# A change to a kernel

A Trainium2 kernel in raw Bass. Each change is traced through the code before it is run; then its result is given, and at the end why.

## The inputs

From the reference program:

~~~python
kernel_name = 'mk_xattn_ffn_d2_seqx_r8_b9f777'
~~~

The reference program's inputs, by name, type and shape:

~~~text
x: float32 [4, 256, 128]
ctx_1024: float32 [4, 256, 128]
L0_xattn_w_cq: float32 [128]
L0_xattn_b_cq: float32 []
L0_xattn_w_c: float32 [128]
L0_xattn_b_c: float32 []
L0_xattn_w_q: float32 [128]
L0_xattn_b_q: float32 []
L0_xattn_W_l: float32 [128, 512]
L0_xattn_b_l: float32 [128]
L0_ffn_Wg: float32 [128, 8]
L0_ffn_W1: float32 [8, 128, 256]
L0_ffn_W2: float32 [8, 128, 256]
L0_ffn_W3: float32 [8, 256, 128]
L1_xattn_W_q: float32 [128, 128]
L1_xattn_W_k: float32 [128, 128]
L1_xattn_W_v: float32 [128, 128]
L1_xattn_W_o: float32 [128, 128]
L1_xattn_b_o: float32 [128]
L1_ffn_kernel: bfloat16 [128, 128]
L1_ffn_input_scale: float32 [1]
L1_ffn_kernel_scale: float32 [1]
L1_ffn_bias: bfloat16 [128]
~~~

## The kernel

This version passes the check below. Parts that the changes do not touch are left out, as marked.

~~~python
import concourse.bass as bass
from concourse import mybir
from contextlib import ExitStack
P = 128
BATCH, SEQ = 4, 256
TOK = BATCH * SEQ
NT = TOK // P
TPB = SEQ // P
HALF = TOK // 2
TPH = NT // 2
E, HID = 8, 256
HB = HID // P
HALVES = ((0, TPH), (TPH, NT))
CHUNKS = ((0, TPH), (TPH, NT - TPB), (NT - TPB, NT))
UNITS = 2 * E
HEADS, HD = 16, 8
HPG = 4
G = HEADS // HPG
QUAD = 32
SHIFT_ROW = 24
EPS = 1e-5
ATT_SCALE = HD ** -0.5
C_AQ, C_AK, C_ONE, C_IOTA, C_ID = 0, 1, 2, 3, 3 + E
N_CONST = C_ID + P
S_WCQ, S_WQ, S_WC, S_B, S_SIN, S_SK, N_SMALL = 0, 1, 2, 3, 6, 7, 8
def build(nc, x_d, ctx_d, ctxT_d, small_d, const_d, wl_d, bl_d, wg_d, w12_d, w3_d,
          wq_d, wk_d, wv_d, wo_d, bo_d, fk_d, fb_d, rw_d, out_d):
    fp32, r32 = mybir.dt.float32, mybir.dt.float32r
    bf16, fp16 = mybir.dt.bfloat16, mybir.dt.float16
    i32, u32 = mybir.dt.int32, mybir.dt.uint32
    ALU = mybir.AluOpType
    ACT = mybir.ActivationFunctionType
    AX = mybir.AxisListType
    stack = ExitStack()
    with stack:
        def sb(name, shape, dt=fp32):
            return stack.enter_context(nc.sbuf_tensor(name, shape, dt))
        def sem(name):
            return stack.enter_context(nc.semaphore(name))
        def plain(ap):
            return ap.bitcast(fp32)
        const = sb("const", [P, N_CONST])
        small = sb("small", [P, N_SMALL])
        ident = const[:, C_ID:C_ID + P]
        ident16 = sb("ident16", [P, P], bf16)
        expo = sb("expo", [P, NT])
# ... lines 47 to 53 left out
        WX = 2 * HID + HB * P
# ... lines 55 to 106 left out
        hids = sb("hids", [P, 2, 2, HB, HALF], r32)
        vall = sb("vall", [P, NT, P])
        vones = sb("vones", [P, TPB, HEADS, QUAD])
        wx_flat = wx[:, :, :, :].rearrange("p e s c -> p (e s c)")
        km = wx_flat[:, 0:G * HPG * SEQ].rearrange("p (g h k) -> p g h k", g=G, h=HPG)
        qs, qa = (wx_flat[:, (G * HPG + G * n) * SEQ:(G * HPG + G * (n + 1)) * SEQ]
                  .rearrange("p (g q) -> p g q", g=G) for n in range(2))
        N_PROBS = HPG * TPB * SEQ
        probs = raw[:, 0:2 * N_PROBS].rearrange("p (u h k q) -> p u h k q", u=2, h=HPG, k=TPB)
        rest = raw[:, 2 * N_PROBS:]
        ks = rest[:, 0:2 * SEQ].rearrange("p (u k) -> p u k", u=2)
        hiQ = rest[:, 2 * SEQ:3 * SEQ]
        hiK = rest[:, 3 * SEQ:4 * SEQ]
        os_ = rest[:, 4 * SEQ:(4 + G) * SEQ].rearrange("p (g q) -> p g q", g=G)
        negm = sb("negm", [P, 2, TPB, P])
        den = sb("den", [P, TPB, G, HPG])
        ao = sb("ao", [P, TPB, P])
        aoT = sb("aoT", [P, SEQ])
        rs = sb("rs", [P, 3])
        f16, xq = (cpT[:, n * HALF:(n + 1) * HALF].bitcast(bf16) for n in range(2))
        xqT, fovf = ctxT[:, 0:HALF].bitcast(bf16), ctxT[:, HALF:TOK].bitcast(fp16)
        vflat = vall[:, :, :].rearrange("p t d -> p (t d)")
        yb, yz = (vflat[:, n * HALF:(n + 1) * HALF].bitcast(bf16) for n in range(2))
        fv = ccT
        fe = attT[:, 0:2, :, :].rearrange("p a b c -> p (a b c)")
        fq = attT[:, 2:4, :, :].rearrange("p a b c -> p (a b c)")
        kq = sb("kq", [P, P], bf16)
        kovf = sb("kovf", [P, P], fp16)
        kv, ke, kr = (bl[:, :], wv[:, :], wl[:, 0, :])
        res = cT[:, :].rearrange("p (t d) -> p t d", t=NT)
        lone = {i: stack.enter_context(nc.psum_tensor(f"bank{i}", [P, 512], fp32)) for i in (0, 1, 2, 7)}
        pair = [stack.enter_context(nc.psum_tensor(f"banks{i}{i + 1}", [P, 1024], fp32)) for i in (3, 5)]
        bk = [lone[i] if i in lone else pair[(i - 3) // 2][:, 512 * ((i - 3) % 2):512 * ((i - 3) % 2 + 1)]
              for i in range(8)]
        names = """ld_x ld_ctx ld_par ld_w ld_att stored
          setup ident16_s v_zero km_zero w12_hi w12_lo w3_hi w3_lo ctx_hi ctx_lo wqk_hi wqk_lo wg_hi wg_lo v_ps v_ev bl_added bo_added
          st1 ag1 ve1 rs1 ln1 st2 ag2 ve2 rs2 ln2 st3 ag3 ve3 rs3 ln3 st4 ag4 ve4 rs4 ln4
          cT_ps cT_ev cpT_ev cw_ps s_ps s_max s_exp s_rinv s_norm aT_ps aT_ev c2q_ps c2q_ev cc_ev
          bsum_s cv_s row_ps row_max row_exp row_inv bcol_ps bcol_ev q2c_ps q2c_ev w14_s z_ps z_add
          xT_ps xT_hi xT_lo logit_ps logit_ev top_s topi_s gap_s gap_exp route_s
          w12_in0 w12_in1 w3_in0 w3_in1 rwT_ps rwT_ev rw_out rwb0 rwb1 uv_ps tanh_s gate_s hid_s hid_hi hid_lo y_ps y_w y_acc accT_ps moe_s
          x3T_ps x3T_hi x3T_lo proj_ps q_hi k_hi qs_s ks_s km_act km_dve s1_ps s1_max mT_ps qa_s s2_ps p_s
          v_s pv_ps o_ev oT_ps den_s ao_s aoT_ps aoT_ev wo_ps x3_s
          rs_s fv_s q_s ovf_s f_s xq_s fT_ps fT_ev f_ps y_s yz_s out_s""".split()
        S = {n: sem(n) for n in names}
        block = stack.enter_context(nc.Block())
        @block.sync
        def _(sp):
            sp.dma_start(xs[:, :, :], x_d).then_inc(S["ld_x"], 16)
            sp.dma_start(ctxT[:, :], ctxT_d).then_inc(S["ld_ctx"], 16)
            sp.dma_start(ctx[:, :, :], ctx_d).then_inc(S["ld_ctx"], 16)
            sp.dma_start(wl[:, :, :], wl_d).then_inc(S["ld_par"], 16)
            sp.dma_start(w12raw, w12_d).then_inc(S["ld_w"], 16)
            sp.dma_start(w3raw, w3_d).then_inc(S["ld_w"], 16)
            def stage(e, parity, what, used):
                if used:
                    sp.wait_ge(S[used[0]], used[1])
                c0, c1 = (0, 2 * HID) if what == "w12" else (2 * HID, WX)
                src = wx[:, e:e + 1, :, c0:c1] if isinstance(e, int) else wx[:, bass.ds(e, 1), :, c0:c1]
                sp.dma_start(plain(wxs[:, parity:parity + 1, :, c0:c1]), plain(src))\
                    .then_inc(S[f"{what}_in{parity}"], 16)
            def spread(e, parity, reused):
                if reused:
                    sp.wait_ge(S["y_w"], 2 * (e - 1))
                src = rw_d[e:e + 1, :] if isinstance(e, int) else rw_d[bass.ds(e, 1), :]
                sp.dma_start(rwb[:, parity, :], src.broadcast_to([P, TOK])).then_inc(S[f"rwb{parity}"], 16)
            sp.wait_ge(S["w12_lo"], E)
            for parity in range(2):
                stage(parity, parity, "w12", None)
            sp.wait_ge(S["w3_lo"], E // 2)
            for parity in range(2):
                stage(parity, parity, "w3", None)
            sp.wait_ge(S["rwT_ev"], 2)
            sp.dma_start(rw_d, rwT[:, :]).then_inc(S["rw_out"], 16)
            sp.wait_ge(S["rw_out"], 16)
            spread(0, 0, False)
            spread(1, 1, False)
            with sp.Fori(1, E // 2) as i:
                for parity in range(2):
                    e = 2 * i + parity
# ... lines 187 to 189 left out
            for c, span in enumerate(CHUNKS):
                sp.wait_ge(S["out_s"], c + 1)
                sp.dma_start(out_d[:, slice(*span), :], res[:, slice(*span), :]).then_inc(S["stored"], 16)
            sp.wait_ge(S["stored"], 16 * len(CHUNKS))
        @block.gpsimd
        def _(pool):
# ... lines 196 to 200 left out
            def inverse_deviation(n, part, span):
                tiles = slice(*span)
                pool.wait_ge(S[f"ag{n}"], span[1])
                pool.tensor_scalar(vpe[:, tiles], mv[:, tiles, 1], EPS, None, ALU.add).then_inc(S[f"ve{n}"], 1)
                pool.wait_ge(S[f"ve{n}"], part + 1)
                pool.tensor_tensor(rstd[:, tiles], vpe[:, tiles], expo[:, tiles], ALU.pow).then_inc(S[f"rs{n}"], 1)
                pool.wait_ge(S[f"rs{n}"], part + 1)
# ... lines 208 to 226 left out
            def hidden_lo(n, p, first):
                for k in range(HB):
                    pool.wait_ge(S["hid_hi"], HB * n + k + 1)
                    if not first:
                        pool.wait_ge(S["y_ps"], n - 1)
                    pool.tensor_tensor(hids[:, p, 1, k, :], hid[:, k, :], plain(hids[:, p, 0, k, :]),
                                       ALU.subtract).then_inc(S["hid_lo"], 1)
            def accumulate(n, p, first):
                pool.wait_ge(S["y_w"], n + 1)
                cols = slice(p * HALF, (p + 1) * HALF)
                if first:
                    pool.tensor_copy(accT[:, cols], yw[:, p, :]).then_inc(S["y_acc"], 1)
                else:
                    pool.wait_ge(S["y_acc"], n - 1)
                    pool.tensor_tensor(accT[:, cols], accT[:, cols], yw[:, p, :], ALU.add)\
                        .then_inc(S["y_acc"], 1)
            for n in range(4):
                hidden_lo(n, n % 2, n < 2)
                if n >= 2:
                    accumulate(n - 2, n % 2, True)
            with pool.Fori(1, UNITS // 4) as i:
                for j in range(4):
                    hidden_lo(4 * i + j, j % 2, False)
                    accumulate(4 * i + j - 2, j % 2, False)
            for p in range(2):
                accumulate(UNITS - 2 + p, p, False)
            for parity in range(2):
                pool.wait_ge(S[f"w12_in{parity}"], 16 * E // 2)
                pool.wait_ge(S[f"w3_in{parity}"], 16 * E // 2)
            pool.memset(km.bitcast(i32), 0).then_inc(S["km_zero"], 1)
            for h in range(2):
                inverse_deviation(3, h, HALVES[h])
            def values(b, first):
                if not first:
                    pool.wait_ge(S["pv_ps"], G * b)
                pool.wait_ge(S["v_ev"], 2)
                src = vall[:, 0:TPB, :] if first else vall[:, bass.ds(TPB * b, TPB), :]
                pool.tensor_copy(vones[:, :, :, 0:HD], src.rearrange("p t (h d) -> p t h d", h=HEADS))\
                    .then_inc(S["v_s"], 1)
            values(0, True)
            with pool.Fori(1, BATCH) as b:
                values(b, False)
            for c, span in enumerate(CHUNKS):
                inverse_deviation(4, c, span)
        @block.scalar
        def _(act):
            act.dma_start(const[:, :], const_d).then_inc(S["ld_par"], 16)
            act.dma_start(small[:, :], small_d).then_inc(S["ld_par"], 16)
            act.dma_start(bl[:, :], bl_d).then_inc(S["ld_par"], 16)
            act.dma_start(wg[:, :], wg_d).then_inc(S["ld_par"], 16)
            for dst, src in ((wqkraw[:, 0, :], wq_d), (wqkraw[:, 1, :], wk_d), (wv[:, :], wv_d),
                             (wo[:, :], wo_d), (bo[:, :], bo_d), (fk[:, :], fk_d), (fb[:, :], fb_d)):
                act.dma_start(dst, src).then_inc(S["ld_att"], 16)
            act.wait_ge(S["ld_par"], 80)
            act.copy(ident16[:, :], ident).then_inc(S["ident16_s"], 1)
            for h in range(2):
                cols = slice(h * HALF, (h + 1) * HALF)
                act.wait_ge(S["cT_ps"], h + 1)
                act.activation(cpT[:, cols], bk[h][:, :], ACT.Identity, scale=small[:, S_WCQ:S_WCQ + 1],
                               bias=small[:, S_WQ:S_WQ + 1]).then_inc(S["cpT_ev"], 1)
                act.copy(cT[:, cols], bk[h][:, :]).then_inc(S["cT_ev"], 1)
            def w12_hi(*experts):
                act.wait_ge(S["ld_w"], 32)
                for e in experts:
                    act.copy(w12[:, e, 0, :], w12raw[:, e, :]).then_inc(S["w12_hi"], 1)
            def row_exp(b):
                act.wait_ge(S["row_max"], b // 2 + 1)
                c0 = (b % 2) * SEQ
                act.activation(brow[:, b * SEQ:(b + 1) * SEQ], bk[b // 2][0:1, c0:c0 + SEQ], ACT.Exp,
                               bias=bnmax[:, b:b + 1], accum_out=bden[:, b:b + 1]).then_inc(S["row_exp"], 1)
            def turned(b):
                act.wait_ge(S["aT_ps"], b + 1)
                act.copy(attT[:, b, :, :], bk[2 + b][:, :]).then_inc(S["aT_ev"], 1)
# ... lines 300 to 331 left out
            def hidden(n, p, first, second):
                for k in range(HB):
                    act.wait_ge(S["uv_ps"], HB * n + k + 1)
                    if not first:
                        act.wait_ge(S["gate_s"], HB * (n - 1) + k + 1)
                    act.activation(tanhs[:, k, :], bk[2 * k][:, :], ACT.Tanh, scale=0.5).then_inc(S["tanh_s"], 1)
                for k in range(HB):
                    act.wait_ge(S["hid_s"], HB * n + k + 1)
                    if not (first or second):
                        act.wait_ge(S["y_ps"], n - 1)
                    act.copy(hids[:, p, 0, k, :], hid[:, k, :]).then_inc(S["hid_hi"], 1)
# ... lines 343 to 348 left out
            for h in range(2):
                act.wait_ge(S["v_ps"], h + 1)
                act.copy(vall[:, h * TPH:(h + 1) * TPH, :], bk[6 + h][:, :]).then_inc(S["v_ev"], 1)
            hidden(1, 1, False, True)
            for n in range(2, 4):
                hidden(n, n % 2, False, False)
            with act.Fori(1, UNITS // 4) as i:
                for j in range(4):
                    hidden(4 * i + j, j % 2, False, False)
            for h in range(2):
                act.wait_ge(S["x3T_ps"], h + 1)
                act.copy(xT[:, 0, h * HALF:(h + 1) * HALF], bk[h][:, :]).then_inc(S["x3T_hi"], 1)
            def proj_hi(m, first):
                act.wait_ge(S["proj_ps"], m + 1)
                if not first:
                    act.wait_ge(S["ks_s"], m)
                act.copy(hiQ.bitcast(r32), bk[0][:, 0:SEQ]).then_inc(S["q_hi"], 1)
                act.activation(hiK.bitcast(r32), bk[0][:, SEQ:2 * SEQ], ACT.Identity,
                               bias=const[:, C_ONE:C_ONE + 1]).then_inc(S["k_hi"], 1)
            def masked_keys(m, g, first):
                act.wait_ge(S["ks_s"], m + 1)
                if not first:
                    act.wait_ge(S["s2_ps"], 2 * (m - 3))
                for j in range(1, HPG):
                    rows = slice(QUAD * j, QUAD * (j + 1))
                    ins = act.copy(km[rows, g, j, :], ks[rows, g % 2, :])
                ins.then_inc(S["km_act"], 1)
            def exps(m, g, r, first):
                act.wait_ge(S["s2_ps"], 2 * m + r + 1)
                if not first:
                    act.wait_ge(S["pv_ps"], m - 1)
                act.activation(probs[:, g % 2, 2 * r:2 * r + 2, :, :].rearrange("p h k q -> p (h k q)"), pair[r][:, :],
                               ACT.Exp, scale=ATT_SCALE).then_inc(S["p_s"], 1)
            def o_copy(m, g):
                act.wait_ge(S["pv_ps"], m + 1)
                act.copy(os_[:, g, :], bk[7][:, SEQ:2 * SEQ]).then_inc(S["o_ev"], 1)
            def act_batch(b, first, last):
                for g in range(G):
                    m = G * b + g
                    ahead = not (last and g >= 2)
                    if ahead:
                        masked_keys(m + 2, (g + 2) % G, first and g < 2)
                    exps(m, g, 0, first and g < 2)
                    if g == 2 and not first:
                        act.wait_ge(S["aoT_ps"], b)
                        act.copy(aoT[:, :], bk[7][:, 0:SEQ]).then_inc(S["aoT_ev"], 1)
                    if not (first and g == 0):
                        o_copy(m - 1, (g - 1) % G)
                    if not (last and g >= 1):
                        proj_hi(m + 3, False)
                    exps(m, g, 1, first and g < 2)
            act.wait_ge(S["km_zero"], 1)
            proj_hi(0, True)
            masked_keys(0, 0, True)
            proj_hi(1, False)
            masked_keys(1, 1, True)
            proj_hi(2, False)
            act_batch(0, True, False)
            with act.Fori(1, BATCH - 1) as b:
                act_batch(b, False, False)
            act_batch(BATCH - 1, False, True)
            def chunk_v(c):
                cols = slice(CHUNKS[c][0] * P, CHUNKS[c][1] * P)
                act.wait_ge(S["ln4"], CHUNKS[c][1])
                act.activation(fv[:, cols], f16[:, cols], ACT.Copy, scale=rs[:, 0:1]).then_inc(S["fv_s"], 1)
            def chunk_overflow(c):
                cols = slice(CHUNKS[c][0] * P, CHUNKS[c][1] * P)
                act.wait_ge(S["q_s"], c + 2)
                act.activation(fovf[:, cols], fq[:, cols], ACT.Copy, scale=144.0).then_inc(S["ovf_s"], 1)
            def chunk_turned(c):
                cols = slice(CHUNKS[c][0] * P, CHUNKS[c][1] * P)
                n = (CHUNKS[c][1] - CHUNKS[c][0]) * P // 2
                act.wait_ge(S["fT_ps"], c + 1)
                act.copy(xqT[:, cols], bk[1 + c % 2][:, 0:n].bitcast(bf16)).then_inc(S["fT_ev"], 1)
            def chunk_scaled(c):
                cols = slice(CHUNKS[c][0] * P, CHUNKS[c][1] * P)
                act.wait_ge(S["f_ps"], c + 1)
                act.activation(yb[:, cols], bk[3 + c][:, 0:(CHUNKS[c][1] - CHUNKS[c][0]) * P], ACT.Copy,
                               scale=rs[:, 2:3]).then_inc(S["y_s"], 1)
# ... lines 428 to 447 left out
        def _(dve):
            def moments(n, span, ready):
                if n > 1 and span[0] == 0:
                    dve.wait_ge(S[f"ln{n - 1}"], NT)
                for t in range(*span):
                    ready(t)
                    dve.bn_stats(stats[:, t, :], xs[:, t, :]).then_inc(S[f"st{n}"], 1)
                for t in range(*span):
                    dve.wait_ge(S[f"st{n}"], t + 1)
                    dve.bn_aggr(mv[:, t, :], stats[:, t, :]).then_inc(S[f"ag{n}"], 1)
            def scaled(n, part, span, out=xn):
                dve.wait_ge(S[f"ag{n}"], span[1])
                dve.wait_ge(S[f"rs{n}"], part + 1)
                for t in range(*span):
                    dve.tensor_scalar(out[:, t, :], xs[:, t, :], mv[:, t, 0:1], rstd[:, t:t + 1],
                                      ALU.subtract, ALU.mult).then_inc(S[f"ln{n}"], 1)
            def norm(n, ready):
                for h in range(2):
                    moments(n, HALVES[h], ready)
                for h in range(2):
                    scaled(n, h, HALVES[h])
# ... lines 469 to 472 left out
            dve.tensor_tensor(xs[:, :, :], xs[:, :, :], bl[:, :].unsqueeze(1).broadcast_to([P, NT, P]),
                              ALU.add).then_inc(S["bl_added"], 1)
            dve.tensor_tensor(bsum[:, 0:1], small[:, S_B:S_B + 1], small[:, S_B + 1:S_B + 2], ALU.add)\
                .then_inc(S["bsum_s"], 1)
# ... lines 477 to 479 left out
            def normed(b):
                for t in range(TPB * b, TPB * (b + 1)):
                    dve.wait_ge(S["s_exp"], t + 1)
                    dve.reciprocal(rinv[:, t:t + 1], rsum[:, t:t + 1]).then_inc(S["s_rinv"], 1)
                    dve.wait_ge(S["s_rinv"], t + 1)
                    dve.tensor_scalar(att[:, t, :], att[:, t, :], rinv[:, t:t + 1], None, ALU.mult)\
                        .then_inc(S["s_norm"], 1)
# ... lines 487 to 528 left out
            def routing():
# ... lines 530 to 542 left out
                dve.wait_ge(S["gap_exp"], 1)
                dve.tensor_scalar(gap[:, 2, :], gap[:, 1, :], 1.0, 2.0, ALU.add, ALU.mult).then_inc(S["route_s"], 1)
                dve.wait_ge(S["route_s"], 2)
                dve.reciprocal(gap[:, 2, :], gap[:, 2, :]).then_inc(S["route_s"], 1)
                dve.wait_ge(S["route_s"], 3)
                dve.tensor_tensor(gap[:, 3, :], gap[:, 1, :], gap[:, 2, :], ALU.mult).then_inc(S["route_s"], 1)
                iota = const[:, C_IOTA:C_IOTA + E].unsqueeze(1).broadcast_to([P, NT, E])
                for r in range(2):
                    dve.wait_ge(S["route_s"], 4)
                    dve.tensor_tensor(route[:, r, :, :], iota, topf[:, :, r:r + 1].broadcast_to([P, NT, E]),
                                      ALU.is_equal).then_inc(S["route_s"], 1)
                for r in range(2):
                    dve.wait_ge(S["route_s"], 5 + r)
                    dve.tensor_tensor(route[:, r, :, :], route[:, r, :, :],
                                      gap[:, 2 + r, :].unsqueeze(2).broadcast_to([P, NT, E]), ALU.mult)\
                        .then_inc(S["route_s"], 1)
                dve.wait_ge(S["route_s"], 8)
                dve.tensor_tensor(rw[:, :, :], route[:, 0, :, :], route[:, 1, :, :], ALU.add).then_inc(S["route_s"], 1)
            def hidden(n, first):
                for k in range(HB):
                    dve.wait_ge(S["tanh_s"], HB * n + k + 1)
                    if not first:
                        dve.wait_ge(S["hid_s"], HB * (n - 1) + k + 1)
                    dve.scalar_tensor_tensor(gated[:, k, :], tanhs[:, k, :], 1.0, bk[2 * k][:, :],
                                             ALU.add, ALU.mult).then_inc(S["gate_s"], 1)
                    dve.wait_ge(S["gate_s"], HB * n + k + 1)
                    if not first:
                        dve.wait_ge(S["hid_lo"], HB * (n - 1) + k + 1)
                    dve.tensor_tensor(hid[:, k, :], gated[:, k, :], bk[2 * k + 1][:, :], ALU.mult)\
                        .then_inc(S["hid_s"], 1)
            def weigh(n, parity, pair, h, first):
                dve.wait_ge(S["y_ps"], n + 1)
                cols = slice(h * HALF, (h + 1) * HALF)
                dve.wait_ge(S[f"rwb{parity}"], 16 * pair + 16)
                if not first:
                    dve.wait_ge(S["y_acc"], n - 1)
                dve.tensor_tensor(yw[:, h, :], bk[4 + h][:, :], rwb[:, parity, cols], ALU.mult)\
                    .then_inc(S["y_w"], 1)
# ... lines 581 to 583 left out
            for n in range(2, 4):
                hidden(n, False)
                weigh(n - 2, 0, 0, n % 2, True)
            with dve.Fori(1, UNITS // 4) as i:
                for j in range(4):
                    hidden(4 * i + j, False)
# ... lines 590 to 592 left out
            for h in range(2):
                tiles = slice(h * TPH, (h + 1) * TPH)
                dve.wait_ge(S["accT_ps"], h + 1)
                dve.tensor_tensor(xs[:, tiles, :], xs[:, tiles, :],
                                  bk[6 + h][:, :].rearrange("p (t d) -> p t d", t=TPH), ALU.add)\
                    .then_inc(S["moe_s"], 1)
                moments(3, HALVES[h], lambda t: dve.wait_ge(S["moe_s"], h + 1))
            for h in range(2):
                scaled(3, h, HALVES[h])
            for h in range(2):
                cols = slice(h * HALF, (h + 1) * HALF)
                dve.wait_ge(S["x3T_hi"], h + 1)
                dve.tensor_tensor(xT[:, 1, cols], bk[h][:, :], plain(xT[:, 0, cols]), ALU.subtract)\
                    .then_inc(S["x3T_lo"], 1)
            dve.wait_ge(S["ld_att"], 7 * 16)
            dve.tensor_tensor(xs[:, :, :], xs[:, :, :], bo[:, :].unsqueeze(1).broadcast_to([P, NT, P]),
                              ALU.add).then_inc(S["bo_added"], 1)
            def stacks(m, g, first):
                dve.wait_ge(S["q_hi"], m + 1)
                dve.wait_ge(S["k_hi"], m + 1)
                if not first:
                    dve.wait_ge(S["s1_ps"], 4 * (m - 3))
                    dve.wait_ge(S["qa_s"], m - 3)
                dve.scalar_tensor_tensor(qs[:, g, :], hiQ, const[:, C_AQ:C_AQ + 1],
                                         bk[0][:, 0:SEQ], ALU.mult, ALU.add).then_inc(S["qs_s"], 1)
                if not first or g >= 2:
                    dve.wait_ge(S["km_act"], m - 1)
                    dve.wait_ge(S["km_dve"], m - 1)
                dve.scalar_tensor_tensor(ks[:, g % 2, :], hiK, const[:, C_AK:C_AK + 1],
                                         bk[0][:, SEQ:2 * SEQ], ALU.mult, ALU.add).then_inc(S["ks_s"], 1)
            def first_keys(m, g, first):
                dve.wait_ge(S["ks_s"], m + 1)
                if not first:
                    dve.wait_ge(S["s2_ps"], 2 * (m - 3))
                dve.tensor_copy(km[0:QUAD, g, 0, :], ks[0:QUAD, g % 2, :]).then_inc(S["km_dve"], 1)
            def maxima(m, g, pieces, first):
                for r in pieces:
                    dve.wait_ge(S["s1_ps"], 4 * m + r + 1)
                    if not first:
                        dve.wait_ge(S["mT_ps"], m - 1)
                    c0 = SHIFT_ROW + 2 * QUAD * (r % 2)
                    dve.tensor_reduce(negm[:, g % 2, r // 2, c0:c0 + QUAD + 1:QUAD],
                                      bk[1 + r % 2][:, :].rearrange("p (h k) -> p h k", h=2),
                                      AX.X, ALU.max, negate=True).then_inc(S["s1_max"], 1)
            def shifted(m, g, first):
                dve.wait_ge(S["mT_ps"], m + 1)
                dve.wait_ge(S["qs_s"], m + 1)
                if not first:
                    dve.wait_ge(S["s2_ps"], 2 * (m - 3))
                dve.tensor_tensor(qa[:, g, :], bk[2][:, 0:SEQ], plain(qs[:, g, :]), ALU.add).then_inc(S["qa_s"], 1)
            def normalise(b):
                for t in range(TPB):
                    bank = bk[7] if t == 0 else bk[0]
                    heads = bank[:, :].rearrange("p (g h r) -> p g h r", g=G, h=HPG)
                    dve.wait_ge(S["oT_ps"], 2 * b + t + 1)
                    dve.reciprocal(den[:, t, :, :].unsqueeze(3), heads[:, :, :, HD:HD + 1]).then_inc(S["den_s"], 1)
                    dve.wait_ge(S["den_s"], 2 * b + t + 1)
                    dve.tensor_tensor(ao[:, t, :].rearrange("p (g h d) -> p g h d", g=G, h=HPG),
                                      heads[:, :, :, 0:HD], den[:, t, :, :].unsqueeze(3).broadcast_to([P, G, HPG, HD]),
                                      ALU.mult).then_inc(S["ao_s"], 1)
            def add_attention(b, tiles):
                dve.wait_ge(S["wo_ps"], b + 1)
                dve.tensor_tensor(xs[:, tiles, :], xs[:, tiles, :],
                                  bk[7][:, 0:SEQ].rearrange("p (t d) -> p t d", t=TPB), ALU.add)\
                    .then_inc(S["x3_s"], 1)
            def dve_batch(b, first, last):
                for g in range(G):
                    m = G * b + g
                    more = not (last and g == G - 1)
                    ahead = not (last and g >= 2)
                    if more:
                        maxima(m + 1, (g + 1) % G, (0,), first and g == 0)
                    shifted(m, g, first)
                    if ahead:
                        stacks(m + 2, (g + 2) % G, first and g < 2)
                    if more:
                        maxima(m + 1, (g + 1) % G, (1,), first and g == 0)
                    if ahead:
                        first_keys(m + 2, (g + 2) % G, first and g < 2)
                    if g == 1 and not first:
                        normalise(b - 1)
                    if g == 3 and not first:
                        tiles = bass.ds(TPB * (b - 1), TPB) if not last else slice(TPB * (b - 1), TPB * b)
                        add_attention(b - 1, tiles)
                    if more:
                        maxima(m + 1, (g + 1) % G, (2, 3), first and g == 0)
            dve.wait_ge(S["bo_added"], 1)
            dve.wait_ge(S["setup"], 1)
            dve.wait_ge(S["km_zero"], 1)
            for m in range(2):
                stacks(m, m, True)
                first_keys(m, m, True)
            maxima(0, 0, range(4), True)
            dve_batch(0, True, False)
            with dve.Fori(1, BATCH - 1) as b:
                dve_batch(b, False, False)
            dve_batch(BATCH - 1, False, True)
            dve.reciprocal(rs[:, 0:2], small[:, S_SIN:S_SIN + 2]).then_inc(S["rs_s"], 1)
            dve.tensor_tensor(rs[:, 2:3], small[:, S_SIN:S_SIN + 1], small[:, S_SK:S_SK + 1], ALU.mult)\
                .then_inc(S["rs_s"], 1)
            def to_e4m3(dst, v, e, q, ovf, scaled_s, step, base, q_s, ovf_s, h):
                dve.wait_ge(S[scaled_s], h + 1)
                dve.tensor_scalar(e.bitcast(i32), v.bitcast(i32), 0x7F800000, None, ALU.bitwise_and)\
                    .then_inc(S[step], 1)
                dve.wait_ge(S[step], base + 1)
                dve.tensor_scalar(e, e, 2.0 ** -6, 1.5 * 2.0 ** 20, ALU.max, ALU.mult).then_inc(S[step], 1)
                dve.wait_ge(S[step], base + 2)
                dve.tensor_tensor(q, v, e, ALU.add).then_inc(S[step], 1)
                dve.wait_ge(S[step], base + 3)
                dve.tensor_tensor(q, q, e, ALU.subtract).then_inc(S[q_s], 1)
                dve.wait_ge(S[q_s], h + 1)
                dve.wait_ge(S[ovf_s], h + 1)
                dve.scalar_tensor_tensor(dst, ovf, 0.0, q, ALU.mult, ALU.add).then_inc(S["xq_s"], 1)
            def chunk_rounded(c):
                cols = slice(CHUNKS[c][0] * P, CHUNKS[c][1] * P)
                to_e4m3(xq[:, cols], fv[:, cols], fe[:, cols], fq[:, cols], fovf[:, cols],
                        "fv_s", "f_s", 3 * (c + 1), "q_s", "ovf_s", c + 1)
            def chunk_out(c):
                cols = slice(CHUNKS[c][0] * P, CHUNKS[c][1] * P)
                tiles = slice(*CHUNKS[c])
                n = CHUNKS[c][1] - CHUNKS[c][0]
                dve.wait_ge(S["y_s"], c + 1)
                dve.tensor_tensor(yz[:, cols].rearrange("p (t d) -> p t d", t=n),
                                  yb[:, cols].rearrange("p (t d) -> p t d", t=n),
                                  fb[:, :].unsqueeze(1).broadcast_to([P, n, P]), ALU.add).then_inc(S["yz_s"], 1)
                dve.wait_ge(S["yz_s"], c + 1)
                dve.tensor_tensor(res[:, tiles, :], xs[:, tiles, :], yz[:, cols].rearrange("p (t d) -> p t d", t=n),
                                  ALU.add).then_inc(S["out_s"], 1)
            f16_tiles = f16.rearrange("p (t d) -> p t d", t=NT)
            for c in range(2):
# ... lines 723 to 728 left out
            normalise(BATCH - 1)
            add_attention(BATCH - 1, slice(NT - TPB, NT))
            moments(4, CHUNKS[2], lambda t: dve.wait_ge(S["x3_s"], BATCH))
            chunk_out(0)
# ... lines 733 to 737 left out
        def _(pe):
            def three(out, w, x, start, stop):
                pe.matmul(out, w[0], x[0], start=start, stop=False)
                pe.matmul(out, w[0], x[1], start=False, stop=False)
                return pe.matmul(out, w[1], x[0], start=False, stop=stop)
            def turn(ln, out, banks):
                for h in range(2):
                    for t in range(TPH):
                        pe.wait_ge(S[ln], h * TPH + t + 1)
                        ins = pe.transpose(bk[banks[h]][:, t * P:(t + 1) * P], xn[:, h * TPH + t, :], ident)
                    ins.then_inc(S[out], 1)
# ... lines 749 to 751 left out
            def scores_of(b):
                pe.wait_ge(S["cpT_ev"], b // 2 + 1)
                for t in range(TPB):
                    tile = b * TPB + t
                    ins = pe.matmul(bk[2 + b][:, t * SEQ:(t + 1) * SEQ], cpT[:, tile * P:(tile + 1) * P],
                                    ctxT[:, b * SEQ:(b + 1) * SEQ], start=True, stop=True)
                ins.then_inc(S["s_ps"], 1)
            def attention_turned(b):
                pe.wait_ge(S["s_norm"], b * TPB + TPB)
                for t in range(TPB):
                    tile = b * TPB + t
                    for q in range(TPB):
                        ins = pe.transpose(bk[2 + b][:, q * SEQ + t * P:q * SEQ + (t + 1) * P],
                                           att[:, tile, q * P:(q + 1) * P], ident)
                ins.then_inc(S["aT_ps"], 1)
# ... lines 767 to 789 left out
            def context_to_query(b):
                pe.wait_ge(S["aT_ev"], b + 1)
                for q in range(TPB):
                    ins = pe.matmul(bk[b // 2][:, (b % 2) * SEQ:(b % 2 + 1) * SEQ], ctx[:, b * TPB + q, :],
                                    attT[:, b, q, :], start=q == 0, stop=q == TPB - 1)
                if b % 2:
                    ins.then_inc(S["c2q_ps"], 1)
# ... lines 797 to 820 left out
            def logits():
                pe.wait_ge(S["wg_lo"], 1)
                for tile in range(NT):
                    cols = slice(tile * P, (tile + 1) * P)
                    ins = three(bk[7][:, tile * E:(tile + 1) * E], (xT[:, 0, cols], xT[:, 1, cols]),
                                (wgs[:, 0, :], wgs[:, 1, :]), True, True)
                ins.then_inc(S["logit_ps"], 1)
# ... lines 828 to 840 left out
            def down(n, pair, parity, h, first):
                pe.wait_ge(S[f"w3_in{parity}"], 16 * pair + 16)
                pe.wait_ge(S["hid_lo"], HB * (n + 1))
                if not first:
                    pe.wait_ge(S["y_w"], n - 1)
                for k in range(HB):
                    c0 = 2 * HID + k * P
                    ins = three(bk[4 + h][:, :], (wxs[:, parity, 0, c0:c0 + P], wxs[:, parity, 1, c0:c0 + P]),
                                (hids[:, h, 0, k, :], hids[:, h, 1, k, :]), k == 0, k == HB - 1)
                ins.then_inc(S["y_ps"], 1)
# ... lines 851 to 867 left out
            for n in range(2, 4):
                up(n, 0, 1, n % 2, False)
                pe.wait_ge(S["rwT_ev"], 2)
                down(n - 2, 0, 0, n % 2, True)
            with pe.Fori(1, UNITS // 4) as i:
                for j in range(4):
                    up(4 * i + j, i, j // 2, j % 2, False)
# ... lines 875 to 877 left out
            for h in range(2):
# ... lines 879 to 882 left out
                ins.then_inc(S["accT_ps"], 1)
            turn("ln3", "x3T_ps", (0, 1))
            def project(m, g, b, first, late):
                if not first:
                    pe.wait_ge(S["ks_s"], m)
                if late is not None:
                    pe.wait_ge(S["ao_s"], late)
                cols = slice(b * SEQ, (b + 1) * SEQ) if isinstance(b, int) else bass.ds(SEQ * b, SEQ)
                for a, src in enumerate((xT, ctxTs)):
                    ins = three(bk[0][:, a * SEQ:(a + 1) * SEQ],
                                (wqk[:, 0, a, g * P:(g + 1) * P], wqk[:, 1, a, g * P:(g + 1) * P]),
                                (src[:, 0, cols], src[:, 1, cols]), True, True)
                ins.then_inc(S["proj_ps"], 1)
            def scores(m, g, r, first):
                pe.wait_ge(S["qs_s"], m + 1)
                pe.wait_ge(S["km_act"], m + 1)
                pe.wait_ge(S["km_dve"], m + 1)
                if r == 1 and not first:
                    pe.wait_ge(S["qa_s"], m)
                elif r > 1 or not first:
                    pe.wait_ge(S["s1_max"], 4 * m + r - 1)
                t, pair = r // 2, r % 2
                pe.matmul(bk[1 + r % 2][:, :], qs[:, g, t * P:(t + 1) * P],
                          km[:, g, 2 * pair:2 * pair + 2, :].rearrange("p h k -> p (h k)"),
                          start=True, stop=True).then_inc(S["s1_ps"], 1)
            def turn_maxima(m, g):
                pe.wait_ge(S["s1_max"], 4 * (m + 1))
                for t in range(TPB):
                    ins = pe.transpose(bk[2][:, t * P:(t + 1) * P], negm[:, g % 2, t, :], ident)
                ins.then_inc(S["mT_ps"], 1)
            def shifted_scores(m, g, r, first):
                pe.wait_ge(S["qa_s"], m + 1)
                if not first:
                    pe.wait_ge(S["p_s"], 2 * (m - 1) + r + 1)
                for a in range(2):
                    j = 2 * r + a
                    for t in range(TPB):
                        ins = pe.matmul(bk[3 + j][:, t * SEQ:(t + 1) * SEQ], km[:, g, j, t * P:(t + 1) * P],
                                        qa[:, g, :], start=True, stop=True)
                ins.then_inc(S["s2_ps"], 1)
            def outputs(m, g, b, r, first):
                pe.wait_ge(S["p_s"], 2 * m + r + 1)
                pe.wait_ge(S["v_s"], b + 1)
                if not first:
                    pe.wait_ge(S["o_ev"], m)
                for j in range(2 * r, 2 * r + 2):
                    for t in range(TPB):
                        ins = pe.matmul(bk[7][QUAD * j:QUAD * (j + 1), SEQ:2 * SEQ], vones[:, t, g * HPG + j, :],
                                        probs[:, g % 2, j, t, :], start=t == 0, stop=t == TPB - 1,
                                        tile_position=(0, QUAD * j))
                if r == 1:
                    ins.then_inc(S["pv_ps"], 1)
            def turn_outputs(b):
                pe.wait_ge(S["o_ev"], G * (b + 1))
                for t in range(TPB):
                    bank = bk[7] if t == 0 else bk[0]
                    for g in range(G):
                        ins = pe.transpose(bank[:, g * P:(g + 1) * P], os_[:, g, t * P:(t + 1) * P], ident)
                    ins.then_inc(S["oT_ps"], 1)
            def turn_normalised(b):
                pe.wait_ge(S["ao_s"], 2 * (b + 1))
                for t in range(TPB):
                    ins = pe.transpose(bk[7][:, t * P:(t + 1) * P], ao[:, t, :], ident)
                ins.then_inc(S["aoT_ps"], 1)
            def output_layer(b):
                pe.wait_ge(S["aoT_ev"], b + 1)
                for t in range(TPB):
                    ins = pe.matmul(bk[7][:, t * P:(t + 1) * P], aoT[:, t * P:(t + 1) * P], wo[:, :],
                                    start=True, stop=True)
                ins.then_inc(S["wo_ps"], 1)
            def pe_batch(b, first, last):
                for g in range(G):
                    m = G * b + g
                    more = not (last and g == G - 1)
                    late = not first and g > 0
                    turn_maxima(m, g)
                    if not late and not (first and g == 0):
                        outputs(m - 1, (g - 1) % G, b if g else b - 1, 0, first and g == 1)
                    if more:
                        scores(m + 1, (g + 1) % G, 1, False)
                    shifted_scores(m, g, 0, first and g == 0)
                    if late:
                        pe.wait_ge(S["o_ev"], m - 1)
                    if late and g == 1:
                        pe.wait_ge(S["ks_s"], m + 3)
                        turn_outputs(b - 1)
                    if late and g == 2:
                        turn_normalised(b - 1)
                    if late and g == 3:
                        output_layer(b - 1)
                    if more:
                        scores(m + 1, (g + 1) % G, 2, False)
                    shifted_scores(m, g, 1, first and g == 0)
                    if more:
                        scores(m + 1, (g + 1) % G, 3, False)
                    if late and g == 1:
                        pe.wait_ge(S["ao_s"], TPB * b)
                    if late and g == 2:
                        pe.wait_ge(S["aoT_ev"], b)
                    if late and g == 3:
                        pe.wait_ge(S["x3_s"], b)
                    if late:
                        outputs(m - 1, g - 1, b, 0, False)
                    if not (first and g == 0):
                        outputs(m - 1, (g - 1) % G, b if g else b - 1, 1, first and g == 1)
                    if not (last and g >= 2):
                        scores(m + 2, (g + 2) % G, 0, False)
                    if not (last and g >= 1):
                        project(m + 3, (g + 3) % G, b + (g + 3) // G, False, TPB * b if late and g == 1 else None)
            pe.wait_ge(S["x3T_lo"], 2)
            pe.wait_ge(S["ctx_lo"], 1)
            pe.wait_ge(S["wqk_lo"], 1)
            project(0, 0, 0, True, None)
            project(1, 1, 0, False, None)
            for r in range(2):
                scores(0, 0, r, True)
            project(2, 2, 0, False, None)
            for r in range(2, 4):
                scores(0, 0, r, True)
            scores(1, 1, 0, False)
            pe_batch(0, True, False)
            with pe.Fori(1, BATCH - 1) as b:
                pe_batch(b, False, False)
            pe_batch(BATCH - 1, False, True)
# ... lines 1007 to 1012 left out
            def chunk_turn(c):
                pe.wait_ge(S["xq_s"], c + 2)
                if c >= 2:
                    pe.wait_ge(S["fT_ev"], c - 1)
                for t in range(*CHUNKS[c]):
                    c0 = (t - CHUNKS[c][0]) * P // 2
                    ins = pe.transpose(bk[1 + c % 2][:, c0:c0 + P // 2].bitcast(bf16), xq[:, t * P:(t + 1) * P],
                                       ident16[:, :])
                ins.then_inc(S["fT_ps"], 1)
            def chunk_product(c):
                pe.wait_ge(S["fT_ev"], c + 1)
                for t in range(*CHUNKS[c]):
                    c0 = (t - CHUNKS[c][0]) * P
                    ins = pe.matmul(bk[3 + c][:, c0:c0 + P], xqT[:, t * P:(t + 1) * P], kq[:, :],
                                    start=True, stop=True)
                ins.then_inc(S["f_ps"], 1)
# ... lines 1029 to 1034 left out
def kernel(**inputs):
    import numpy as np
    import concourse.bacc as bacc
    from concourse import mybir
    from concourse.bass_utils import run_bass_kernel_spmd as run
    a = {k: np.asarray(v) for k, v in inputs.items()}
    def rows(v):
        return np.ascontiguousarray(np.broadcast_to(v.reshape(1, -1), (P, v.size)))
    def tiles(v):
        return np.ascontiguousarray(v.reshape(NT, P, P).transpose(1, 0, 2))
    def stacked(w):
        out = np.zeros((P, G, HPG, 4, HD), w.dtype)
        out[:, :, :, 0:3, :] = w.reshape(P, G, HPG, 1, HD)
        return out.reshape(P, G * P)
    const = np.zeros((P, N_CONST), np.float32)
    row = np.arange(P) % QUAD
    const[:, C_AQ] = -1.0 * (row // HD == 1)
    const[:, C_AK] = -1.0 * (row // HD == 2) + 1.0 * (row == SHIFT_ROW)
    const[:, C_ONE] = row == SHIFT_ROW
    const[:, C_IOTA:C_IOTA + E] = np.arange(E)
# ... lines 1055 to 1070 left out
    args = [nc.dram_tensor(f"in_{k}", v.shape, mybir.dt.from_np(v.dtype), kind="ExternalInput").ap()
            for k, v in arrays.items()]
    out = nc.dram_tensor("out", (P, NT, P), mybir.dt.float32, kind="ExternalOutput").ap()
    routing = nc.dram_tensor("routing", (E, TOK), mybir.dt.float32, kind="Internal").ap()
# ... lines 1075 to 1078 left out
~~~

## The check

Each version is built for the chip and then run in the instruction-level simulator with its race detector on. The run must end, and the outputs must be finite and agree with the reference within bounds. A version can fail by a data race, a semaphore race, a deadlock, NaN or inf, wrong values, a read of memory that it has not written, or a refusal by the build. The simulator fills memory that was never written with NaN and refuses most reads of bytes that still belong to an earlier tile.

## Change 1, to the kernel above

~~~diff
--- before.py
+++ after.py
@@ -21,6 +21,7 @@
 EPS = 1e-5
 ATT_SCALE = HD ** -0.5
 C_AQ, C_AK, C_ONE, C_IOTA, C_ID = 0, 1, 2, 3, 3 + E
+C_ZERO = C_IOTA
 N_CONST = C_ID + P
 S_WCQ, S_WQ, S_WC, S_B, S_SIN, S_SK, N_SMALL = 0, 1, 2, 3, 6, 7, 8
 def build(nc, x_d, ctx_d, ctxT_d, small_d, const_d, wl_d, bl_d, wg_d, w12_d, w3_d,
@@ -145,7 +146,7 @@
           bsum_s cv_s row_ps row_max row_exp row_inv bcol_ps bcol_ev q2c_ps q2c_ev w14_s z_ps z_add
           xT_ps xT_hi xT_lo logit_ps logit_ev top_s topi_s gap_s gap_exp route_s
           w12_in0 w12_in1 w3_in0 w3_in1 rwT_ps rwT_ev rw_out rwb0 rwb1 uv_ps tanh_s gate_s hid_s hid_hi hid_lo y_ps y_w y_acc accT_ps moe_s
-          x3T_ps x3T_hi x3T_lo proj_ps q_hi k_hi qs_s ks_s km_act km_dve s1_ps s1_max mT_ps qa_s s2_ps p_s
+          x3T_ps x3T_hi x3T_lo proj_ps q_hi k_hi qs_s ks_s km_act km_pool s1_ps s1_max mT_ps qa_s s2_ps p_s
           v_s pv_ps o_ev oT_ps den_s ao_s aoT_ps aoT_ev wo_ps x3_s
           rs_s fv_s q_s ovf_s f_s xq_s fT_ps fT_ev f_ps y_s yz_s out_s""".split()
         S = {n: sem(n) for n in names}
@@ -260,12 +261,31 @@
                 if not first:
                     pool.wait_ge(S["pv_ps"], G * b)
                 pool.wait_ge(S["v_ev"], 2)
-                src = vall[:, 0:TPB, :] if first else vall[:, bass.ds(TPB * b, TPB), :]
+                src = vall[:, TPB * b:TPB * (b + 1), :] if isinstance(b, int) else vall[:, bass.ds(TPB * b, TPB), :]
                 pool.tensor_copy(vones[:, :, :, 0:HD], src.rearrange("p t (h d) -> p t h d", h=HEADS))\
                     .then_inc(S["v_s"], 1)
+            def masked_keys(m, g, first):
+                pool.wait_ge(S["ks_s"], m + 1)
+                if not first:
+                    pool.wait_ge(S["s2_ps"], 2 * (m - 3))
+                for j in range(2, HPG):
+                    rows = slice(QUAD * j, QUAD * (j + 1))
+                    pool.tensor_tensor(km[rows, g, j, :], ks[rows, g % 2, :],
+                                       const[rows, C_ZERO:C_ZERO + 1].broadcast_to([QUAD, SEQ]), ALU.add).then_inc(S["km_pool"], 1)
+                    pool.wait_ge(S["km_pool"], 2 * m + j - 1)
+            def pool_batch(b, first, last):
+                for g in range(G):
+                    if not (last and g >= 2):
+                        masked_keys(G * b + g + 2, (g + 2) % G, first and g < 2)
+                    if g == 0 and not first:
+                        values(b, False)
+            for m in range(2):
+                masked_keys(m, m, True)
             values(0, True)
-            with pool.Fori(1, BATCH) as b:
-                values(b, False)
+            pool_batch(0, True, False)
+            with pool.Fori(1, BATCH - 1) as b:
+                pool_batch(b, False, False)
+            pool_batch(BATCH - 1, False, True)
             for c, span in enumerate(CHUNKS):
                 inverse_deviation(4, c, span)
         @block.scalar
@@ -369,7 +389,7 @@
                 act.wait_ge(S["ks_s"], m + 1)
                 if not first:
                     act.wait_ge(S["s2_ps"], 2 * (m - 3))
-                for j in range(1, HPG):
+                for j in range(2):
                     rows = slice(QUAD * j, QUAD * (j + 1))
                     ins = act.copy(km[rows, g, j, :], ks[rows, g % 2, :])
                 ins.then_inc(S["km_act"], 1)
@@ -392,11 +412,14 @@
                     if g == 2 and not first:
                         act.wait_ge(S["aoT_ps"], b)
                         act.copy(aoT[:, :], bk[7][:, 0:SEQ]).then_inc(S["aoT_ev"], 1)
+                    late = g == 1 and not first
+                    if not (last and g >= 1) and not late:
+                        proj_hi(m + 3, False)
+                    exps(m, g, 1, first and g < 2)
                     if not (first and g == 0):
                         o_copy(m - 1, (g - 1) % G)
-                    if not (last and g >= 1):
+                    if not (last and g >= 1) and late:
                         proj_hi(m + 3, False)
-                    exps(m, g, 1, first and g < 2)
             act.wait_ge(S["km_zero"], 1)
             proj_hi(0, True)
             masked_keys(0, 0, True)
@@ -607,24 +630,20 @@
             dve.wait_ge(S["ld_att"], 7 * 16)
             dve.tensor_tensor(xs[:, :, :], xs[:, :, :], bo[:, :].unsqueeze(1).broadcast_to([P, NT, P]),
                               ALU.add).then_inc(S["bo_added"], 1)
-            def stacks(m, g, first):
+            def stack_queries(m, g, first):
                 dve.wait_ge(S["q_hi"], m + 1)
-                dve.wait_ge(S["k_hi"], m + 1)
                 if not first:
                     dve.wait_ge(S["s1_ps"], 4 * (m - 3))
                     dve.wait_ge(S["qa_s"], m - 3)
                 dve.scalar_tensor_tensor(qs[:, g, :], hiQ, const[:, C_AQ:C_AQ + 1],
                                          bk[0][:, 0:SEQ], ALU.mult, ALU.add).then_inc(S["qs_s"], 1)
+            def stack_keys(m, g, first):
+                dve.wait_ge(S["k_hi"], m + 1)
                 if not first or g >= 2:
                     dve.wait_ge(S["km_act"], m - 1)
-                    dve.wait_ge(S["km_dve"], m - 1)
+                    dve.wait_ge(S["km_pool"], 2 * (m - 1))
                 dve.scalar_tensor_tensor(ks[:, g % 2, :], hiK, const[:, C_AK:C_AK + 1],
                                          bk[0][:, SEQ:2 * SEQ], ALU.mult, ALU.add).then_inc(S["ks_s"], 1)
-            def first_keys(m, g, first):
-                dve.wait_ge(S["ks_s"], m + 1)
-                if not first:
-                    dve.wait_ge(S["s2_ps"], 2 * (m - 3))
-                dve.tensor_copy(km[0:QUAD, g, 0, :], ks[0:QUAD, g % 2, :]).then_inc(S["km_dve"], 1)
             def maxima(m, g, pieces, first):
                 for r in pieces:
                     dve.wait_ge(S["s1_ps"], 4 * m + r + 1)
@@ -662,13 +681,13 @@
                     ahead = not (last and g >= 2)
                     if more:
                         maxima(m + 1, (g + 1) % G, (0,), first and g == 0)
+                    if ahead:
+                        stack_queries(m + 2, (g + 2) % G, first and g < 2)
                     shifted(m, g, first)
                     if ahead:
-                        stacks(m + 2, (g + 2) % G, first and g < 2)
+                        stack_keys(m + 2, (g + 2) % G, first and g < 2)
                     if more:
                         maxima(m + 1, (g + 1) % G, (1,), first and g == 0)
-                    if ahead:
-                        first_keys(m + 2, (g + 2) % G, first and g < 2)
                     if g == 1 and not first:
                         normalise(b - 1)
                     if g == 3 and not first:
@@ -680,8 +699,8 @@
             dve.wait_ge(S["setup"], 1)
             dve.wait_ge(S["km_zero"], 1)
             for m in range(2):
-                stacks(m, m, True)
-                first_keys(m, m, True)
+                stack_queries(m, m, True)
+                stack_keys(m, m, True)
             maxima(0, 0, range(4), True)
             dve_batch(0, True, False)
             with dve.Fori(1, BATCH - 1) as b:
@@ -895,8 +914,10 @@
                 ins.then_inc(S["proj_ps"], 1)
             def scores(m, g, r, first):
                 pe.wait_ge(S["qs_s"], m + 1)
-                pe.wait_ge(S["km_act"], m + 1)
-                pe.wait_ge(S["km_dve"], m + 1)
+                if r % 2 == 0:
+                    pe.wait_ge(S["km_act"], m + 1)
+                else:
+                    pe.wait_ge(S["km_pool"], 2 * (m + 1))
                 if r == 1 and not first:
                     pe.wait_ge(S["qa_s"], m)
                 elif r > 1 or not first:
@@ -975,6 +996,9 @@
                     shifted_scores(m, g, 1, first and g == 0)
                     if more:
                         scores(m + 1, (g + 1) % G, 3, False)
+                    turning = late and g == 1
+                    if not (last and g >= 1) and not turning:
+                        project(m + 3, (g + 3) % G, b + (g + 3) // G, False, None)
                     if late and g == 1:
                         pe.wait_ge(S["ao_s"], TPB * b)
                     if late and g == 2:
@@ -985,10 +1009,10 @@
                         outputs(m - 1, g - 1, b, 0, False)
                     if not (first and g == 0):
                         outputs(m - 1, (g - 1) % G, b if g else b - 1, 1, first and g == 1)
+                    if not (last and g >= 1) and turning:
+                        project(m + 3, (g + 3) % G, b + (g + 3) // G, False, TPB * b)
                     if not (last and g >= 2):
                         scores(m + 2, (g + 2) % G, 0, False)
-                    if not (last and g >= 1):
-                        project(m + 3, (g + 3) % G, b + (g + 3) // G, False, TPB * b if late and g == 1 else None)
             pe.wait_ge(S["x3T_lo"], 2)
             pe.wait_ge(S["ctx_lo"], 1)
             pe.wait_ge(S["wqk_lo"], 1)
~~~

### Trace

1. The hunks in order.
 - Constants: `C_ZERO = C_IOTA` is added.
 - Names: semaphore `km_dve` becomes `km_pool`.
 - Pool: `values` slices by integer when `b` is an int. New `masked_keys` writes `km` rows 64-127. New `pool_batch` interleaves it with `values`.
 - Activation: `masked_keys` covers j = 0, 1. `proj_hi(m+3)` and `exps(m,g,1)` precede `o_copy(m-1)`, except that a late g == 1 puts `proj_hi` last.
 - Vector: `stacks` splits into `stack_queries` and `stack_keys`. `first_keys` goes. Queries move before `shifted`.
 - Tensor: `scores` waits on `km_act` or `km_pool` by parity of r. `project(m+3)` moves before the outputs, except in the turning iteration.

2. Is `C_ZERO` really zero? `const[:, C_IOTA:C_IOTA + E] = np.arange(E)` gives column 3 the value 0. The add therefore keeps the key value. The operands are SBUF slices of 32 partitions starting at 64 and 96, and no PSUM is touched, so the Pool engine may run it. An r32 output from a Pool `tensor_tensor` already occurs in `hidden_lo`. Column 3 is loaded with `const` before `ks_s` can advance, since `stacks` already reads `const`.

3. Are all head rows written? Activation writes rows 0-63 (j = 0, 1) and Pool writes rows 64-127 (j = 2, 3). Off-head rows come from the memset. Pool's first copy follows `wait_ge(ks_s, 1)`, and Vector passed `km_zero` before producing it, so the memset is ordered too.

4. `km_pool` counts. For m = 0 the waits after the increments are 1 and 2; for m = 5 they are 11 and 12. `scores(m, odd)` waits 2(m+1), which is 12 for m = 5. Even r uses heads 0, 1 and waits `km_act`; odd r uses heads 2, 3 and waits `km_pool`. Shifted scores follow both kinds on the Tensor queue. Only Pool increments this semaphore, so no other increment can meet a wait.

5. Slot reuse. `km` slot g for m = 6 waits `s2_ps` >= 6, so the shifted scores of m = 2 are complete, and the unshifted ones precede them. `ks[g % 2]` for m = 6 waits `km_act` >= 5 and `km_pool` >= 10, which covers both readers of m = 4. `qs` for m = 6 waits `s1_ps` >= 12 and `qa_s` >= 3, so m = 2 has been read by Tensor and Vector.

6. Can Pool's `values(b)` block keys that Tensor needs first? For b = 1 Pool runs keys of m = 6, then waits `pv_ps` >= 4. That comes from `outputs(3, 3, 0, 1, ...)` in Tensor iteration m = 4. Before it Tensor needs the odd scores of m = 5, whose keys were made in batch 0. Keys of m = 7 are needed only in iteration 6. The first `values(0)` waits behind keys 0 and 1, needed anyway. `outputs(4)` sits in iteration 5 and finds `v_s` = 2. No cycle.

7. Startup. Tensor issues project 0 and project 1 (`ks_s` 1), scores(0, 0..1), project 2 (`ks_s` 2). Vector makes both stacks before `maxima(0)`, so the `ks_s` 2 that project 2 needs is given before Vector waits there. Keys 2 and 3 carry no `s2_ps` wait, being first uses. This start proceeds.

8. Ordinary iteration m = 4, g = 0. Activation does keys 6, `exps` 0, `proj_hi(7)`, `exps` 1, `o_copy(3)`. Tensor issues `project(7)` after scores 3, needing `ks_s` >= 7, which Vector gives after `shifted(4)`. Then `exps(4,·,1)` needs `s2_ps` 10, already issued, and `pv_ps` 3 from iteration 3. `o_copy(3)` gets `pv_ps` 4 from the following outputs.

9. Turning iteration m = 5. `turn_outputs(0)` needs `o_ev` 4, given at the end of Activation's iteration 4, and `ks_s` 8, given before `normalise(0)`. `ao_s` 2 releases `outputs(4)`, then `project(8)`. Activation does `exps`, `o_copy(4)`, `proj_hi(8)` in the matching order. Banks 0 and 7 are thus free when rewritten.

10. Iterations g = 2 and 3 of the middle batches place `project` before the `aoT_ev` and `x3_s` waits, while Activation copies `aoT` before `proj_hi`; `turn_normalised` was issued earlier, so this closes. The last batch projects only at g = 0 on both queues, and keys stop after g = 1 on Pool, Activation and Vector.

11. The split of `stacks`: which waits left the query read? Previously both `q_hi` and `k_hi` preceded `qs`. Now `stack_queries` has only `dve.wait_ge(S["q_hi"], m + 1)` and then reads `bk[0][:, 0:SEQ]`. In `proj_hi`, `q_hi` rises after the first copy, and Activation next reads `bk[0][:, SEQ:2 * SEQ]` for `hiK`. The `k_hi` wait comes only in `stack_keys`. Does anything else order them?

12. For m = 0, Vector starts `qs` when `q_hi` = 1 while Activation starts the `hiK` activation on the same 2 KiB bank 0, all four quadrants. The other waits (`s1_ps`, `qa_s`) concern older m and order nothing here. The same holds for m = 1 and every later trip where Vector is waiting on `q_hi`. In batch trips `shifted` now follows the query read, so `mT_ps` cannot delay it either.

13. The bytes differ and both are reads, so the values as data do not race. The Trainium skill's PSUM page, however, says a ScalarE read together with a VectorE read in one bank and quadrant raises a collision even at disjoint columns, and that colliding reads return wrong data. The surrounding code honours bank ownership elsewhere: Tensor waits `aoT_ev` before writing the other columns of bank 7. Whether the detector counts a pair of reads is not shown by the printed lines.

14. Could `hiQ` or `hiK` be overwritten early? `proj_hi(m)` waits `ks_s` >= m, and `ks` follows `qs` on the FIFO Vector queue. That hazard closes. Bank 0 is likewise rewritten by Tensor only after `ks_s`.

15. Weighing. Lines left out do not touch this exchange. Counts, slots and the cross-engine order close, and no deadlock or wrong value was found. The one opening is the unordered Activation/Vector access to bank 0 at the first projection, present from m = 0. The forecast is a PSUM bank conflict there, held with moderate confidence because both accesses are reads.

Verdict before the run: it fails with a data race (chance of passing: 47 in 100).

### Result

The version failed with a data race.

~~~text
PsumBankConflict: PSUM bank conflict (core 0): DVE READ(bank0) and the earlier Activation READ(bank0) both use PSUM bank 0, partitions 0-31, and nothing orders them: the earlier instruction is Activation instruction #126 and engine DVE is only synchronized with Activation instructions through #125.
Prior Instruction I-711 : ACT Activation out=[dt.float32r@raw_set+4864:[[6144, 128], [1, 256]]] in=[dt.float32@bank0_set+256:[[512, 128], [1, 256]], dt.float32@const_set+2:[[139, 128], [1, 1]], 1, 0] func=ActivationFunctionType.Identity  update:S[k_hi]++1
Current Instruction I-1426 : DVE TensorScalarPtr wait:S[q_hi]>=1 out=[dt.float32r@wx_set+4096:[[12288, 128], [1, 256]]] in=[dt.float32@raw_set+4608:[[6144, 128], [1, 256]], dt.float32@const_set:[[139, 128], [1, 1]], dt.float32@bank0_set:[[512, 128], [1, 256]]] op0=AluOpType.mult reverse0=False op1=AluOpType.add reverse1=False apply_transpose=False is_tensor_scalar_addr=False is_scalar_tensor_tensor=True is_tensor_tensor_scan=False negate_second_output=False  update:S[qs_s]++1
~~~

## Trying a fix

Steps 11 to 13 found this. I-711 is the `hiK` read of bank 0 that raises `k_hi`; I-1426 is the `qs` read, waiting only for `q_hi` >= 1. The query read must wait for `k_hi` as well, which keeps its place before `shifted`.

~~~diff
--- before.py
+++ after.py
@@ -633,4 +633,5 @@
             def stack_queries(m, g, first):
                 dve.wait_ge(S["q_hi"], m + 1)
+                dve.wait_ge(S["k_hi"], m + 1)
                 if not first:
                     dve.wait_ge(S["s1_ps"], 4 * (m - 3))
~~~

`k_hi` = m + 1 comes from the last bank 0 read of `proj_hi(m)`, so both Activation reads finish before Vector touches the bank, in every trip. It directly follows `q_hi` on Activation with no wait between, so no new cycle can form. The later bank 0 writes still wait for `ks_s` or `ao_s`. The remaining risk is a second fault in the reordered batches or in left-out lines, which the first message hid; recounting the printed waits shows none. Chance of passing: 90 in 100.

The patched version failed with a data race.

~~~text
RaceCondition: Serialization hazard (Pool instruction with Q7 core 4 reading SBUF partitions 64-79 then Pool instruction with Q7 core 0 reading SBUF partitions 64-79): the earlier instruction is Pool instruction #89 and engine Pool is only synchronized with Pool instructions through #88 when the current instruction issues; two Q7 cores both reading, or both writing, the same 16 SBUF partitions at the same time can corrupt data and hang the Pool engine (seen on trn2 hardware). Make the Pool engine wait for the earlier instruction's completion before it issues the current one.
Earlier instruction:
I-331 :  PL TensorCopy wait:S[v_ev]>=2 out=[dt.float32@vones_set:[[1024, 128], [32, 32], [1, 8]]] in=[dt.float32@vall_set:[[1024, 128], [1, 256]]]  update:S[v_s]++1
Current instruction:
[cut]
~~~

### A second try, on top of the first

The bank 0 fault is gone, and a second one that it hid now shows; the message is cut at the current instruction. Earlier Pool #89, I-331, is the `values` copy over 128 partitions, `update:S[v_s]++1`, where core 4 serves partitions 64-79. The next `masked_keys` reads `km` and `ks` rows from partition 64, and the cores are counted from there, so core 0 serves 64-79. Pool is synchronized only through #88, since nothing waits for #89: `ks_s` comes from Vector, and the `km_pool` counts that Pool has waited for come from key adds issued before #89. The change set this off by placing `masked_keys` after `values`. Pool must see `v_s` >= b + 1 before the next keys. A wait at the end of `values` covers all four batches; the opposite order is closed by the wait after each key add.

~~~diff
--- before.py
+++ after.py
@@ -265,4 +265,5 @@
                 pool.tensor_copy(vones[:, :, :, 0:HD], src.rearrange("p t (h d) -> p t h d", h=HEADS))\
                     .then_inc(S["v_s"], 1)
+                pool.wait_ge(S["v_s"], b + 1)
             def masked_keys(m, g, first):
                 pool.wait_ge(S["ks_s"], m + 1)
~~~

Only `values` raises `v_s`, once per batch, so b + 1 is exactly the count after its own copy, for b = 0, the loop and b = 3. The wait depends on an instruction already issued and cannot deadlock. The memset before the first keys is ordered through `km_zero` and `ks_s`, and the closing `inverse_deviation` keeps the 128-partition mapping. A third fault hidden until now, in reordered batches or left-out lines, remains possible, though the printed waits close. Chance of passing: 87 in 100.

The patched version passed the check.

The pass confirms both waits together. The patch cures both faults, and the patched version was not run on a chip. It gives up Pool's overlap of `values` with the next keys and Vector's query read beside the `hiK` read. "Nothing waits for #89" is false: `outputs` has `pe.wait_ge(S["v_s"], b + 1)`, but Pool did not wait. "Reads `km`" is false: `km` is written. The first try's "shows none" missed this gap.

## Why change 1 failed

Two rules decide this case. The first is the bank × quadrant rule of the Trainium skill's page on PSUM, which counts two reads at disjoint columns as well. Before the change, `dve.wait_ge(S["k_hi"], m + 1)` stood in `stacks` ahead of the query read.

The second comes from the checker's message: two Q7 cores may not both read, or both write, the same 16 partitions at one time. The skill's GPSIMD page adds that consecutive Pool instructions are no barrier between cores. Before the change, the printed Pool compute instructions all spanned 128 partitions, so each core kept its own 16.

A chip could be harmed by the first fault too: the PSUM page measured a ScalarE read against a VectorE read raising the collision error, with colliding readers mostly getting wrong data. By the second message, the Pool overlap can corrupt data and hang the engine. This kernel was not run on a chip.

The trace in hindsight. Step 11 decided the first fault by listing the waits that left the query read, and step 12 placed the overlap at m = 0. Step 13 left open whether the detector counts two reads; the result settles that it does. The counts in steps 4, 5, 8 and 9 hold.

The trace missed the second fault. Step 2 noted the operands that start at partitions 64 and 96, and step 6 placed `values` among the keys, but neither asked which core serves which partitions. Step 15's "The one opening" is therefore wrong, and its "Lines left out do not touch this exchange" rested on unprinted lines. The failing runs stopped too early to test the deadlock reasoning of steps 6 and 8 to 10; the pass of the patched version agrees with it.

To carry over. When a stage that reads two halves of one PSUM bank is split in two, check that the first part is still ordered against every other engine's access to that bank in the same quadrants, reads of the other columns included. When work on a partition slice moves to Pool, check also that Pool waits for the earlier instruction wherever a different core would read, or write, the same 16 partitions, since the cores are counted from each instruction's start partition.
